# A change to a kernel

A Trainium2 kernel in raw Bass. Each change is traced through the code before it is run; then its result is given, and at the end why.

## The inputs

From the reference program:

~~~python
kernel_name = 'mk_prb_d1_jaxref_r4_fc8c6e'
_drawn_inputs = setup_inputs
def setup_inputs(seed: int=0):
    np.random.seed(seed)
    _w = jnp.asarray
    def _L0_attn_setup():
        import jax, jax.numpy as jnp
        import numpy as np
        H = 16
        D_IN = 512
        D_H = D_IN // H
        key = jax.random.key(seed)
        k1, k2, k3 = jax.random.split(key, 3)
        b, L = (2, 512)
        x = jax.random.normal(k1, (b, L, D_IN), dtype=jnp.float32)
        W_qkv = jax.random.normal(k2, (3 * D_IN, D_IN), dtype=jnp.float32) * D_IN ** (-0.5)
        W_o = jax.random.normal(k3, (D_IN, D_IN), dtype=jnp.float32) * D_IN ** (-0.5)
        return {'x': x, 'W_qkv': W_qkv, 'W_o': W_o}
    _L0_attn_in = _L0_attn_setup()
    def _L0_ffn_setup():
        import jax, jax.numpy as jnp
        import numpy as np
        EPS = 1e-06
        Q_B = 128.0
        def layer_norm(x):
            mean = jnp.mean(x, axis=-1, keepdims=True)
            var = jnp.var(x, axis=-1, keepdims=True)
            return (x - mean) / jnp.sqrt(var + EPS)
        def absmax_quant(x):
            gamma = jnp.max(jnp.abs(x), axis=-1, keepdims=True)
            x_hat = jnp.clip(x * Q_B / gamma, -Q_B + EPS, Q_B - EPS)
            return x_hat * gamma / Q_B
        def ternarize_weights(w):
            gamma = jnp.mean(jnp.abs(w))
            return jnp.sign(jnp.round(w / (gamma + EPS))) * gamma
        def bitlinear(x, w):
            xn = layer_norm(x)
            x_hat = xn + jax.lax.stop_gradient(absmax_quant(xn) - xn)
            w_hat = w + jax.lax.stop_gradient(ternarize_weights(w) - w)
            return jnp.einsum('bsd,od->bso', x_hat, w_hat)
        key = jax.random.key(seed)
        k1, k2, k3 = jax.random.split(key, 3)
        B, S, D = (4, 512, 512)
        x = jax.random.normal(k1, (B, S, D), dtype=jnp.float32)
        w_fc = jax.random.normal(k2, (4 * D, D), dtype=jnp.float32) / np.sqrt(D)
        w_proj = jax.random.normal(k3, (D, 4 * D), dtype=jnp.float32) / np.sqrt(4 * D)
        return {'x': x, 'w_fc': w_fc, 'w_proj': w_proj}
    _L0_ffn_in = _L0_ffn_setup()
    _d = {'L0_attn_x': _L0_attn_in['x'], 'L0_attn_W_qkv': _L0_attn_in['W_qkv'], 'L0_attn_W_o': _L0_attn_in['W_o'], 'L0_ffn_w_fc': _L0_ffn_in['w_fc'], 'L0_ffn_w_proj': _L0_ffn_in['w_proj']}
    _x0 = _d['L0_attn_x']
    _d['L0_attn_x'] = jax.random.normal(jax.random.fold_in(jax.random.key(seed), 1), (8, 1024, 512), dtype=_x0.dtype)
    del _x0
    return _d
def setup_inputs(seed=0):
    import zlib
    import numpy as np
    out = dict(_drawn_inputs(seed))
    spreads = {}
    factors = {}
    for name, (base, spread) in spreads.items():
        noise = np.random.default_rng([zlib.crc32(name.encode()), seed]).standard_normal(out[name].shape)
        drawn = base * np.exp(spread * noise) if base else spread * noise
        out[name] = jnp.asarray(drawn.astype(out[name].dtype))
    for name, factor in factors.items():
        out[name] = (out[name] * factor).astype(out[name].dtype)
    return out
~~~

## The kernel

This version passes the check below. Parts that the changes do not touch are left out, as marked.

~~~python
from contextlib import ExitStack
import concourse.bass as bass
from concourse import mybir
F32 = mybir.dt.float32
F32R = mybir.dt.float32r
F16 = mybir.dt.float16
ALU = mybir.AluOpType
ACT = mybir.ActivationFunctionType
AX = mybir.AxisListType
P = 128
B, L, D = 8, 1024, 512
H, DH = 16, 32
F = 4 * D
E3 = 3 * D
CD = D // P
CF = F // P
# ... lines 17 to 19 left out
BANK = 512
# ... lines 21 to 24 left out
HG = 4
GROUPS = B * H // HG
KT_N = L // P
UNITS = 2 * KT_N
STACK = 3 * DH
AUG = STACK + 2
HEAD = L * DH
POOLED = 6
def lin(g, k, c=0):
    if isinstance(g, int):
        return k * g + c
    r, a, o = g
    return r * (a * k) + (o * k + c)
def shift(g, d):
    return g + d if isinstance(g, int) else (g[0], g[1], g[2] + d)
def wait(eng, sem, value):
    if not isinstance(value, int) or value > 0:
        eng.wait_ge(sem, value)
def weight_stage(nc, W_qkv, W_o, w_fc, w_proj, keep):
    n_w = F * D
    with ExitStack() as ctx:
        sb = lambda name, shape, dt=F32: ctx.enter_context(nc.sbuf_tensor(name, shape, dt))
        sem = lambda name: ctx.enter_context(nc.semaphore(name))
        wqkv = sb("wqkv_rows", [P, 12, D])
        wo = sb("wo_rows", [P, 4, D])
        wfc = sb("wfc_rows", [P, CF, D])
        wproj = sb("wproj_rows", [P, CD, F])
        t1 = sb("ternary_fc_rows", [P, CF, D], F16)
        t2 = sb("ternary_proj_rows", [P, CD, F], F16)
        id32 = keep["id32"]
        id16 = sb("id16", [P, P], F16)
        ones16 = sb("ones16", [P, P], F16)
        part = sb("per_partition", [P, 4])
        total = sb("over_partitions", [P, 4])
        thr = sb("thresholds", [P, 6])
        ps = ctx.enter_context(nc.psum_tensor("weight_psum", [P, 4, BANK], F32))
        ps16 = ctx.enter_context(nc.psum_tensor("weight_psum16", [P, 3, 2 * BANK], F16))
        psw = ctx.enter_context(nc.psum_tensor("colsum_psum", [P, BANK], F32))
        ld = {k: sem(f"loaded_{k}") for k in ("qkv", "fc", "o", "proj")}
        ident, parts, reduced, step = sem("ident"), sem("parts"), sem("reduced"), sem("vector_step")
# ... lines 65 to 73 left out
        def _(sp):
# ... lines 75 to 79 left out
        def _(pool):
            nc.gpsimd.memset(id32[:], 0.0)
            nc.gpsimd.memset(id16[:], 0.0).then_inc(ident, 1)
            pool.wait_ge(ident, 1)
            for m in (id32, id16):
                nc.gpsimd.affine_select(out=m[:], in_=m[:], compare_op=ALU.not_equal, fill=1.0, base=0,
                                        pattern=[[-1, P]], channel_multiplier=1).then_inc(ident, 1)
            for k, value in enumerate((-0.5, EPS_LN, EPS_BIT)):
                nc.gpsimd.memset(keep["powers"][:, 4 * k:4 * k + 4], value)
            nc.gpsimd.memset(ones16[:], 1.0)
            nc.gpsimd.memset(keep["ones32"][:], 1.0).then_inc(ident, 1)
            for k, op in enumerate((bass.bass_isa.ReduceOp.max, bass.bass_isa.ReduceOp.add, bass.bass_isa.ReduceOp.add)):
                pool.wait_ge(parts, k + 1)
                nc.gpsimd.partition_all_reduce(total[:, k:k + 1], part[:, k:k + 1], P, op).then_inc(reduced, 1)
        @block.vector
        def _(dve):
            count = [0]
            def link(ins):
                count[0] += 1
                ins.then_inc(step, 1)
                dve.wait_ge(step, count[0])
            dve.wait_ge(ld["qkv"], 16)
            nc.vector.tensor_reduce(part[:, 0:1], wqkv[:], axis=AX.XY, op=ALU.max,
                                    apply_absolute_value=True).then_inc(parts, 1)
# ... lines 104 to 107 left out
            def low_parts():
                for u, (c, j) in enumerate(u32):
# ... lines 110 to 113 left out
            def ternary(k, name, rows, out, thr0, gamma):
                dve.wait_ge(ld[name], 16)
                flat = rows[:].rearrange("p a b -> p (a b)")
                nc.vector.tensor_reduce(part[:, k:k + 1], rows[:], axis=AX.XY, op=ALU.add,
                                        apply_absolute_value=True).then_inc(parts, 1)
# ... lines 119 to 139 left out
        def _(pe):
            pe.wait_ge(ident, 4)
            pe.wait_ge(ld["qkv"], 16)
            for u, (c, j) in enumerate(u32):
                wait(pe, free32, u - 3)
                for r in range(4):
                    last = nc.tensor.transpose(ps[:, u % 4, r * P:(r + 1) * P],
                                               wqkv[:, 4 * j + r, c * P:(c + 1) * P], id32[:])
                last.then_inc(full32, 1)
            def unit16(u, tiles):
                wait(pe, out16, u - 2)
                for r, tile in enumerate(tiles):
                    last = nc.tensor.transpose(ps16[:, u % 3, r * P:(r + 1) * P], tile, id16[:])
                last.then_inc(full16, 1)
# ... lines 154 to 162 left out
            for c in range(CD):
                for r in range(4):
                    last = nc.tensor.transpose(ps[:, c, r * P:(r + 1) * P], wo[:, r, c * P:(c + 1) * P], id32[:])
                last.then_inc(wo_full, 1)
            pe.wait_ge(out16, 16 + CF)
            for f in range(CF):
                last = nc.tensor.matmul(psw[:], ones16[:], keep["t2T"][:, f, :], start=(f == 0), stop=(f == CF - 1))
            last.then_inc(cs_full, 1)
        @block.scalar
        def _(act):
            act.wait_ge(scaled, 1)
            for u, (c, j) in enumerate(u32):
# ... lines 175 to 184 left out
def token_stage(nc, x, qkv_dram, yx_dram, keep):
# ... lines 186 to 188 left out
    with ExitStack() as ctx:
        sb = lambda name, shape, dt=F32: ctx.enter_context(nc.sbuf_tensor(name, shape, dt))
        sem = lambda name: ctx.enter_context(nc.semaphore(name))
        xs = sb("x_rows", [P, 2, 4, D])
        x2 = sb("x_normed", [P, 4, D])
# ... lines 194 to 202 left out
        cen = sb("centred", [P, D])
# ... lines 204 to 208 left out
        psA = ctx.enter_context(nc.psum_tensor("psA", [P, 4, BANK], F32))
        psB = ctx.enter_context(nc.psum_tensor("psB", [P, 2, BANK], F32))
        psC = ctx.enter_context(nc.psum_tensor("psC", [P, 2, BANK], F32))
# ... lines 212 to 215 left out
        x2_ready, t_full, xh_ready, xl_ready = sem("x2_ready"), sem("t_full"), sem("xh_ready"), sem("xl_ready")
        a_full, g_ready, sq_ready = sem("a_full"), sem("g_ready"), sem("sq_ready")
# ... lines 218 to 235 left out
        def turn(t, k):
            return k * (t // 2) if isinstance(t, int) else t[0] * k + (t[2] // 2) * k
        def at(t):
            return t if isinstance(t, int) else t[0] * t[1] + t[2]
        @block.sync
        def _(sp):
            sp.dma_start(xs[:, 0], x_v[0]).then_inc(x_loaded[0], 16)
            def body(t, s, has_next):
                if has_next:
                    nxt = shift(t, 1)
                    wait(sp, y_stored[1 - s], turn(nxt, 16))
                    sp.dma_start(xs[:, 1 - s], x_v[at(nxt)]).then_inc(x_loaded[1 - s], 16)
# ... lines 248 to 257 left out
        def _(pool):
# ... lines 259 to 276 left out
            def body(t, s, has_next):
                if has_next:
                    norm(shift(t, 1), 1 - s)
                for j in range(1, UNITS1):
                    pool.wait_ge(g_ready, lin(t, UNITS1, j + 1))
                    if j == 1:
                        wait(pool, st_full, lin(t, 1))
# ... lines 284 to 292 left out
        def _(dve):
            def stats(t, s):
                dve.wait_ge(x_loaded[s], turn(t, 16) + 16)
                for i in range(4):
                    last = nc.vector.bn_stats(bn[:, i, :], xs[:, s, i, :])
                last.then_inc(bn_done, 1)
                dve.wait_ge(bn_done, lin(t, 1, 1))
                nc.vector.memset(sm[:, 7, 0:1], 0.0)
                for i in range(4):
                    last = nc.vector.bn_aggr(mv[:, i, :], bn[:, i, :])
                last.then_inc(mv_ready, 1)
            def normed(t, s):
                dve.wait_ge(pool_step, lin(t, PS, PS))
                dve.wait_ge(mv_ready, lin(t, 1, 1))
                wait(dve, t_full, lin(t, 4))
                for i in range(4):
                    last = nc.vector.tensor_scalar(x2[:, i, :], xs[:, s, i, :], mv[:, i, 0:1], sm[:, 6, i:i + 1],
                                                   ALU.subtract, ALU.mult)
                last.then_inc(x2_ready, 1)
# ... lines 312 to 316 left out
            def add_square(t, j):
                dve.wait_ge(sq_ready, lin(t, UNITS1, j + 1))
                if j == 1:
                    wait(dve, st_full, lin(t, 1))
# ... lines 321 to 324 left out
            def body(t, s, has_next):
                if has_next:
                    stats(shift(t, 1), 1 - s)
                wait(dve, y_full, lin(t, 4))
                for j in range(UNITS1):
                    dve.wait_ge(g_ready, lin(t, UNITS1, j + 1))
                    pair = slice(2 * j, 2 * j + 2)
                    gj = g[:, j % 4, :].rearrange("p (a b) -> p a b", a=2)
                    nc.vector.tensor_scalar(hh[:, pair, :], gj, S["inv1"], None, ALU.mult).then_inc(hh_ready, 1)
# ... lines 334 to 336 left out
                    nc.vector.scalar_tensor_tensor(hl[:, pair, :], gj, S["inv1"], hh[:, pair, :],
                                                   ALU.mult, ALU.subtract).then_inc(hl_ready, 1)
                    if j == 4 and has_next:
                        normed(shift(t, 1), 1 - s)
                add_square(t, UNITS1 - 1)
                if has_next:
                    low(shift(t, 1), 1 - s)
# ... lines 344 to 362 left out
                for i in range(4):
# ... lines 364 to 366 left out
                    else:
                        wait(dve, y_ready, lin(t, 4))
# ... lines 369 to 378 left out
        def _(act):
            def high(t, s):
                for c in range(CD):
                    act.wait_ge(t_full, lin(t, 4, c + 1))
                    nc.scalar.copy(xh[:, s, c, :], psC[:, (1 - s + c) % 2, :]).then_inc(xh_ready, 1)
            def square(t, j):
# ... lines 385 to 387 left out
                else:
                    wait(act, sq_added, lin(t, last_adds))
                nc.scalar.activation(sq[:, j % 2, :], g[:, j % 4, :], ACT.Square).then_inc(sq_ready, 1)
            def body(t, s, has_next):
                for j in range(UNITS1):
                    act.wait_ge(a_full, lin(t, UNITS1, j + 1))
# ... lines 394 to 396 left out
                    else:
                        wait(act, hl_ready, lin(t, UNITS1, j - 3))
                        wait(act, g_added, lin(t, last_adds, j - 3))
# ... lines 400 to 404 left out
                for u in range(12):
                    i, third = divmod(u, THIRDS)
                    if u == 6 and has_next:
                        high(shift(t, 1), 1 - s)
                    act.wait_ge(b_full, lin(t, 12, u + 1))
                    if third == 0:
                        wait(act, qkv_stored[i % 2], lin(t, 32, 16 * (i // 2)))
# ... lines 412 to 417 left out
        def _(pe):
            def transposes(t, s, first=False):
                pe.wait_ge(x2_ready, lin(t, 1, 1))
                for c in range(CD):
                    if c >= 2:
                        pe.wait_ge(xl_ready, lin(t, 4, c - 1))
                    elif not first:
                        wait(pe, cen_ready, lin(t, 4, c - 5))
                    for i in range(4):
                        last = nc.tensor.transpose(psC[:, (1 - s + c) % 2, i * P:(i + 1) * P],
                                                   x2[:, i, c * P:(c + 1) * P], keep["id32"][:])
                    last.then_inc(t_full, 1)
            def body(t, s, has_next):
                pe.wait_ge(xl_ready, lin(t, 4, 4))
                for j in range(UNITS1):
                    wait(pe, g_ready, lin(t, UNITS1, j - 1))
                    for b in range(2):
                        f = 2 * j + b
                        for c in range(CD):
                            w = keep["t1T"][:, c, f * P:(f + 1) * P]
                            for k, xx in enumerate((xh, xl)):
                                last = nc.tensor.matmul(psA[:, 2 * (j % 2) + b, :], w, xx[:, s, c, :],
                                                        start=(c == 0 and k == 0), stop=(c == CD - 1 and k == 1))
                    last.then_inc(a_full, 1)
                for u in range(12):
                    i, third = divmod(u, THIRDS)
                    if u == 6 and has_next:
                        transposes(shift(t, 1), 1 - s)
                    wait(pe, b_out, lin(t, 12, u - 1))
                    cols = slice(third * BANK, (third + 1) * BANK)
                    terms = [(xx, ww, c) for c in range(CD) for xx, ww in ((xh, "wh"), (xh, "wl"), (xl, "wh"))]
                    for k, (xx, ww, c) in enumerate(terms):
                        last = nc.tensor.matmul(psB[:, u % 2, :], xx[:, s, c, i * P:(i + 1) * P], keep[ww][:, c, cols],
                                                start=(k == 0), stop=(k == len(terms) - 1))
                    last.then_inc(b_full, 1)
                pe.wait_ge(g_added, lin(t, last_adds, last_adds))
                pe.wait_ge(sq_added, lin(t, last_adds, last_adds))
                if has_next:
                    pe.wait_ge(xl_ready, lin(t, 4, 8))
                else:
                    pe.wait_ge(cen_ready, lin(t, 4))
                for q, acc in enumerate((gacc, sqacc)):
                    for i in range(4):
                        for b in range(2):
                            last = nc.tensor.matmul(psC[:, (s + 4) % 2, 4 * q + i:4 * q + i + 1],
                                                    acc[:, b * BANK + i * P:b * BANK + (i + 1) * P],
                                                    keep["ones32"][:, 0:1], start=(b == 0), stop=(b == 1))
                last.then_inc(st_full, 1)
                pe.wait_ge(hl_ready, lin(t, UNITS1, UNITS1))
                for i in range(4):
                    if i == 1:
                        pe.wait_ge(st_out, lin(t, 1, 1))
                    elif i >= 2:
                        pe.wait_ge(cen_ready, lin(t, 4, i - 1))
                    for f in range(CF):
                        for k, h in enumerate((hh, hl)):
                            last = nc.tensor.matmul(psC[:, (s + 5 + i) % 2, :], h[:, f, i * P:(i + 1) * P],
                                                    keep["t2T"][:, f, :], start=(f == 0 and k == 0),
                                                    stop=(f == CF - 1 and k == 1))
# ... lines 477 to 489 stand in the diff
    blocks = qkv_dram.rearrange("t e -> (t e)").rearrange("(m h p x) -> m p h x", h=HG, p=P, x=HEAD // P)
    with ExitStack() as ctx:
        sb = lambda name, shape, dt=F32: ctx.enter_context(nc.sbuf_tensor(name, shape, dt))
        sem = lambda name: ctx.enter_context(nc.semaphore(name))
        qn = sb("q_rows", [P, HG, KT_N, DH])
        kn = sb("k_rows", [P, HG, KT_N, DH])
        v = sb("v_rows", [P, 2, HG, KT_N, DH])
        qs = sb("q_stack", [P, 2, KT_N, 3, DH])
        ks = sb("k_stack", [P, 2, KT_N, 3, DH])
        qT = sb("q_stackT", [P, 2, HG, L], F32R)
        kT = sb("k_stackT", [P, 2, HG, L], F32R)
        pr = sb("probs", [P, 8, HG, BANK])
        acc = sb("probs_sum", [P, 2, HG, BANK])
        oraw = sb("out_raw", [P, 2, BANK])
        rden = sb("inverse_denominators", [P, BANK])
        on = sb("out_normed", [P, 2, BANK])
        mx = sb("half_maxima", [P, HG, KT_N, 2])
        nm = sb("negated_maxima", [P, 2, KT_N])
        au = sb("maxima_parts", [P, 2, 2, KT_N])
        rows = sb("maxima_rows", [2 * KT_N, 2, P])
        psX = ctx.enter_context(nc.psum_tensor("scores_for_maxima", [P, 2, BANK], F32))
        psS = ctx.enter_context(nc.psum_tensor("scores", [P, 2, 2, BANK], F32))
        psO = ctx.enter_context(nc.psum_tensor("outputs", [P, BANK], F32))
        psM = ctx.enter_context(nc.psum_tensor("misc", [P, BANK], F32))
        qk_loaded, v_loaded = sem("qk_loaded"), [sem("v_loaded0"), sem("v_loaded1")]
        ones_set = sem("ones_set")
        hi_ready, lo_ready = sem("hi_ready"), sem("lo_ready")
        t_full, t_out = sem("stacks_transposed"), sem("stacksT_ready")
        x_full, max_done, aug_step = sem("max_scores_full"), sem("max_done"), sem("maxima_step")
        a_full, rows_ready = sem("maxima_transposed"), sem("maxima_rows_ready")
        aug_loaded = [sem(f"maxima_loaded{h}") for h in range(HG)]
        s_full, exp_done, pv_done = sem("scores_full"), sem("exp_done"), sem("pv_done")
        added = sem("probs_added")
        d_full, d_out, oraw_out, on_ready = sem("den_full"), sem("den_out"), sem("out_raw_ready"), sem("out_normed_ready")
        ot_stored = [sem("ot_stored0"), sem("ot_stored1")]
        block = ctx.enter_context(nc.Block())
        def slot(g):
            return g % 2 if isinstance(g, int) else g[2] % 2
        def turn(g, k):
            return k * (g // 2) if isinstance(g, int) else g[0] * k + (g[2] // 2) * k
        def at(g):
            return g if isinstance(g, int) else g[0] * g[1] + g[2]
        def groups(eng, body):
            body(-1, False, True)
            body(0, True, True)
            with eng.Fori(0, (GROUPS - 4) // 2) as m:
                body((m, 2, 1), True, True)
                body((m, 2, 2), True, True)
# ... lines 538 to 543 stand in the diff
                    if (e[0] != "D" and nxt) or (e[0] == "D" and cur and not (e[1] and first))]
        def freed(g, e):
            if e[0] == "T":
                return t_out, lin(shift(g, 1), 4 * HG, 4 * e[1] + e[2] + 1)
            if e[0] == "A":
                return rows_ready, lin(shift(g, 1), HG, e[1] + 1)
            return d_out, lin(shift(g, -e[1]), 2, e[2] + 1)
        @block.sync
        def _(sp):
            def load_block(dst, g, section):
                group = at(g)
                return sp.dma_start(dst.rearrange("p h i d -> p h (i d)"), blocks[group + (group // 4) * 8 + 4 * section])
            def load_qk(g):
                wait(sp, lo_ready, lin(g, 2 * HG))
                load_block(qn[:], g, 0).then_inc(qk_loaded, 16)
                load_block(kn[:], g, 1).then_inc(qk_loaded, 16)
            def load_maxima(g, h):
                sp.wait_ge(rows_ready, lin(g, HG, h + 1))
                sp.dma_start(qT[STACK:AUG, slot(g), h, :].bitcast(F32).rearrange("a (i c) -> a i c", c=P),
                             rows[:, h % 2, :]).then_inc(aug_loaded[h], 16)
            def store_ot(g, hf):
                sp.wait_ge(on_ready, lin(g, 2, hf + 1))
                sp.dma_start(ot_dram[at(g)][hf], on[:, hf, :]).then_inc(ot_stored[hf], 16)
            def body(g, cur, nxt):
                n = shift(g, 1)
                if nxt:
                    wait(sp, pv_done, lin(g, UNITS))
                    load_block(v[:, slot(n)], n, 2).then_inc(v_loaded[slot(n)], 16)
                for w in range(UNITS):
                    for e in misc(g, w, cur, nxt):
                        if e[0] == "A":
# ... lines 575 to 581 stand in the diff
            store_ot(GROUPS - 1, 1)
            for hf in range(2):
                sp.wait_ge(ot_stored[hf], 16 * GROUPS)
        @block.gpsimd
        def _(pool):
            nc.gpsimd.memset(qT[96:P, :, :, :].bitcast(F32), 0.0)
            nc.gpsimd.memset(kT[96:P, :, :, :].bitcast(F32), 1.0).then_inc(ones_set, 1)
            def body(g, cur, nxt):
                if not cur:
                    return
                for hf in range(2):
                    wait(pool, d_full, lin(g, 2, hf - 1))
                    for j in range(1, POOLED):
                        pool.wait_ge(exp_done, lin(g, 2 * UNITS, 2 * (8 * hf + j) + 2))
                        if j > 1:
                            pool.wait_ge(added, lin(g, 2 * (POOLED - 1), (POOLED - 1) * hf + j - 1))
                        nc.gpsimd.tensor_tensor(acc[:, hf], pr[:, 0] if j == 1 else acc[:, hf], pr[:, j],
                                                ALU.add).then_inc(added, 1)
            groups(pool, body)
        @block.scalar
        def _(act):
            def build(g, h):
                act.wait_ge(qk_loaded, lin(g, 32, 32))
                wait(act, t_full, lin(g, 4 * HG, 4 * h - 4))
                for src, dst, step in ((kn, ks, 2), (qn, qs, 1)):
                    hi = dst[:, h % 2].bitcast(F32R)[:, :, 0:step + 1:step, :]
                    nc.scalar.copy(hi, src[:, h].unsqueeze(2).to_broadcast([P, KT_N, 2, DH])).then_inc(hi_ready, 1)
            def exp(g, w, hp):
                act.wait_ge(s_full, lin(g, 2 * UNITS, 2 * w + hp + 1))
                if hp == 0:
                    j, q = w % 8, w // 8 - 1
                    wait(act, pv_done, lin(g, UNITS, w - 7))
                    if j < POOLED:
                        wait(act, added, lin(g, 2 * (POOLED - 1), (POOLED - 1) * q + max(j, 1)))
                    else:
                        wait(act, d_full, lin(g, 2, q + 1))
                nc.scalar.activation(pr[:, w % 8, 2 * hp:2 * hp + 2, :], psS[:, hp], ACT.Exp,
                                     scale=scale).then_inc(exp_done, 1)
            def evacuate(g, h, q):
                act.wait_ge(t_full, lin(g, 4 * HG, 4 * h + q + 1))
                dst = (kT, qT)[q // 2]
                nc.scalar.copy(dst[0:STACK, slot(g), h, (q % 2) * BANK:(q % 2 + 1) * BANK],
                               psM[0:STACK, :]).then_inc(t_out, 1)
            def out_raw(g, hf):
                act.wait_ge(pv_done, lin(g, UNITS, 8 * hf + 8))
                wait(act, on_ready, lin(g, 2, hf - 1))
                nc.scalar.copy(oraw[:, hf, :], psO[:]).then_inc(oraw_out, 1)
            def body(g, cur, nxt):
# ... lines 630 to 637 stand in the diff
                        evacuate(n, e[1], e[2])
                    if cur:
# ... lines 640 to 652 stand in the diff
        def _(dve):
            def build(g, h):
                for k, (src, dst, hi, lo) in enumerate(((kn, ks, 0, 1), (qn, qs, 0, 2))):
                    dve.wait_ge(hi_ready, lin(g, 2 * HG, 2 * h + k + 1))
                    nc.vector.tensor_tensor(dst[:, h % 2].bitcast(F32R)[:, :, lo, :], src[:, h], dst[:, h % 2, :, hi, :],
                                            ALU.subtract).then_inc(lo_ready, 1)
            def maximum(g, r):
                dve.wait_ge(x_full, lin(g, per_head * HG, r + 1))
                h, t, kh = r // per_head, r % per_head // 2, r % 2
                nc.vector.tensor_reduce(mx[:, h, t, kh:kh + 1], psX[:, r % 2, :], axis=AX.X, op=ALU.max).then_inc(max_done, 1)
            def split_maxima(g, h):
                dve.wait_ge(max_done, lin(g, per_head * HG, per_head * (h + 1)))
                wait(dve, a_full, lin(g, HG, h - 1))
                nc.vector.tensor_reduce(nm[:, h % 2, :], mx[:, h], axis=AX.X, op=ALU.max, negate=True).then_inc(aug_step, 1)
                dve.wait_ge(aug_step, lin(g, 3 * HG, 3 * h + 1))
                nc.vector.tensor_copy(au[:, h % 2, 0, :].bitcast(F32R), nm[:, h % 2, :]).then_inc(aug_step, 1)
                dve.wait_ge(aug_step, lin(g, 3 * HG, 3 * h + 2))
                nc.vector.tensor_tensor(au[:, h % 2, 1, :].bitcast(F32R), nm[:, h % 2, :], au[:, h % 2, 0, :],
                                        ALU.subtract).then_inc(aug_step, 1)
            def copy_rows(g, h):
                dve.wait_ge(a_full, lin(g, HG, h + 1))
                wait(dve, aug_loaded[h % 2 + 2 * (1 - h // 2)], lin(g, 16, 16 * (h // 2)))
                nc.vector.tensor_copy(rows[:, h % 2, :], psM[0:2 * KT_N, 0:P]).then_inc(rows_ready, 1)
            def normalise(g, hf):
                dve.wait_ge(d_full, lin(g, 2, hf + 1))
                wait(dve, on_ready, lin(g, 2, hf))
                nc.vector.reciprocal(rden[:], psM[:]).then_inc(d_out, 1)
                dve.wait_ge(d_out, lin(g, 2, hf + 1))
                dve.wait_ge(oraw_out, lin(g, 2, hf + 1))
                wait(dve, ot_stored[hf], lin(g, 16))
                nc.vector.tensor_tensor(on[:, hf, :], oraw[:, hf, :], rden[:], ALU.mult).then_inc(on_ready, 1)
            def body(g, cur, nxt):
# ... lines 685 to 709 stand in the diff
        def _(pe):
            def scores(g, w, hp):
                hf, i = divmod(w, KT_N)
                wait(pe, exp_done, lin(g, 2 * UNITS, 2 * w + hp - 1))
                if w == 0:
                    if hp == 0:
                        pe.wait_ge(t_out, lin(g, 4 * HG, 4 * HG))
                    for h in (2 * hp, 2 * hp + 1):
                        pe.wait_ge(aug_loaded[h], lin(g, 16, 16))
                for k in range(2):
                    h = 2 * hp + k
# ... lines 721 to 737 stand in the diff
                    pe.wait_ge(t_out, lin(g, 4 * HG, 4 * h + 4))
# ... lines 739 to 811 stand in the diff
    out_v = out.rearrange("b (p f i) d -> b f p i d", p=P, f=2, i=4)
    with ExitStack() as ctx:
        sb = lambda name, shape, dt=F32: ctx.enter_context(nc.sbuf_tensor(name, shape, dt))
        sem = lambda name: ctx.enter_context(nc.semaphore(name))
        ot = sb("attention_out", [P, 2, HG, BANK])
        y = sb("x_plus_ffn", [P, 2, 4, D])
        ps = ctx.enter_context(nc.psum_tensor("projected", [P, 4, BANK], F32))
        loaded = [sem("ot_loaded0"), sem("ot_loaded1")]
        y_loaded = [sem("y_loaded0"), sem("y_loaded1")]
        stored = [sem("out_stored0"), sem("out_stored1")]
        full, summed = sem("projection_full"), sem("summed")
        block = ctx.enter_context(nc.Block())
        @block.sync
        def _(sp):
            def load(b, f, k):
                sp.dma_start(ot[:, f], ot_v[b][f]).then_inc(loaded[f], 16)
                sp.dma_start(y[:, f], yx_v[b][f]).then_inc(y_loaded[f], 16)
            load(0, 0, 0)
            load(0, 1, 0)
            with sp.Fori(1, B) as b:
                for f in range(2):
                    sp.wait_ge(summed, b * 8 + (4 * f - 4))
                    sp.dma_start(out_v[b - 1][f], y[:, f]).then_inc(stored[f], 16)
                    sp.dma_start(ot[:, f], ot_v[b][f]).then_inc(loaded[f], 16)
                    sp.wait_ge(stored[f], b * 16)
                    sp.dma_start(y[:, f], yx_v[b][f]).then_inc(y_loaded[f], 16)
            for f in range(2):
                sp.wait_ge(summed, 8 * B - 4 + 4 * f)
                sp.dma_start(out_v[B - 1][f], y[:, f]).then_inc(stored[f], 16)
            for f in range(2):
                sp.wait_ge(stored[f], 16 * B)
        @block.tensor
        def _(pe):
            def body(b):
                for f in range(2):
                    pe.wait_ge(loaded[f], lin(b, 16, 16))
                    for i in range(4):
                        wait(pe, summed, lin(b, 8, 4 * f + i - 3))
                        for c in range(CD):
                            last = nc.tensor.matmul(ps[:, i, :], ot[:, f, c, i * P:(i + 1) * P], keep["woT"][:, c, :],
                                                    start=(c == 0), stop=(c == CD - 1))
                        last.then_inc(full, 1)
# ... lines 854 to 857 left out
        def _(dve):
# ... lines 859 to 864 left out
def build(nc, x, W_qkv, W_o, w_fc, w_proj, out):
    qkv_dram = nc.dram_tensor("qkv_scratch", (B * L, E3), F32).ap()
    yx_dram = nc.dram_tensor("x_plus_ffn_scratch", (B * L, D), F32).ap()
    ot_dram = nc.dram_tensor("attention_scratch", (GROUPS, 2, P, BANK), F32).ap()
    with ExitStack() as ctx:
        sb = lambda name, shape, dt=F32: ctx.enter_context(nc.sbuf_tensor(name, shape, dt))
        keep = {
            "id32": sb("id32", [P, P]), "ones32": sb("ones32", [P, 32]), "powers": sb("powers_and_epsilons", [P, 12]),
            "woT": sb("woT", [P, CD, D]),
        }
        scalars = sb("scalars", [P, 8])
        names = ("scale", "unscale", "gamma1", "gamma2", "inv1", "ninv1", "gamma12")
        keep["scal"] = {k: scalars[:, j:j + 1] for j, k in enumerate(names)}
        with ExitStack() as weights:
            wsb = lambda name, shape, dt: weights.enter_context(nc.sbuf_tensor(name, shape, dt))
            keep["wh"] = wsb("wqkvT_hi", [P, CD, E3], F16)
            keep["wl"] = wsb("wqkvT_lo", [P, CD, E3], F16)
            keep["t1T"] = wsb("ternary_fcT", [P, CD, F], F16)
            keep["t2T"] = wsb("ternary_projT", [P, CF, D], F16)
            keep["colsum"] = wsb("ternary_proj_sums", [P, D], F32)
            weight_stage(nc, W_qkv, W_o, w_fc, w_proj, keep)
            token_stage(nc, x.rearrange("b l d -> (b l) d"), qkv_dram, yx_dram, keep)
        attention_stage(nc, qkv_dram, ot_dram, keep)
        output_stage(nc, ot_dram, yx_dram, out, keep)
_INS = ["L0_attn_x", "L0_attn_W_qkv", "L0_attn_W_o", "L0_ffn_w_fc", "L0_ffn_w_proj"]
def kernel(**inputs):
# ... lines 891 to 895 left out
    for name in _INS:
        a = np.ascontiguousarray(inputs[name])
        arrays[f"in_{name}"] = a
        args.append(nc.dram_tensor(f"in_{name}", a.shape, mybir.dt.from_np(a.dtype), kind="ExternalInput").ap())
    out = nc.dram_tensor("out_0", (B, L, D), F32, kind="ExternalOutput").ap()
    build(nc, *args, out)
    r = run_bass_kernel_spmd(nc, [arrays], core_ids=[0])
    return r.results[0]["out_0"]
~~~

## The check

Each version is built for the chip and then run in the instruction-level simulator with its race detector on. The run must end, and the outputs must be finite and agree with the reference within bounds. A version can fail by a data race, a semaphore race, a deadlock, NaN or inf, wrong values, a read of memory that it has not written, or a refusal by the build. The simulator fills memory that was never written with NaN and refuses most reads of bytes that still belong to an earlier tile.

## Change 1, to the kernel above

~~~diff
--- before.py
+++ after.py
@@ -477,13 +477,13 @@
                     last.then_inc(y_full, 1)
             transposes(0, 0, first=True)
             steps(pe, body)
-MISC = {1: [("T", 0, 0), ("T", 0, 1), ("T", 0, 2)], 2: [("T", 0, 3), ("D", 1, 1)],
-        3: [("T", 1, 0), ("T", 1, 1)], 4: [("T", 1, 2), ("T", 1, 3)],
-        5: [("T", 2, 0), ("T", 2, 1)], 6: [("T", 2, 2), ("T", 2, 3)],
-        7: [("A", 0), ("T", 3, 0)], 8: [("T", 3, 1), ("T", 3, 2)], 9: [("T", 3, 3)],
-        10: [("A", 1), ("D", 0, 0)], 12: [("A", 2)], 15: [("A", 3)]}
-MAXIMA = [0, 0, 0] + [6] * 9 + [5] * 2 + [0] * 2
-BUILD = {0: [0, 1], 3: [2], 5: [3]}
+MISC = {0: [("T", 0, 0), ("T", 0, 1), ("T", 0, 2), ("T", 0, 3)], 1: [("D", 1, 1)],
+        2: [("T", 1, 0), ("T", 1, 1)], 3: [("T", 1, 2), ("T", 1, 3)],
+        5: [("T", 2, 0), ("T", 2, 1), ("A", 0)], 6: [("T", 2, 2), ("T", 2, 3)],
+        7: [("T", 3, 0), ("T", 3, 1)], 8: [("T", 3, 2), ("T", 3, 3), ("A", 1)],
+        10: [("D", 0, 0)], 11: [("A", 2)], 14: [("A", 3)]}
+MAXIMA = [0] + [5] * 12 + [4] + [0] * 2
+BUILD = {1: (1, 2), 4: (1, 3), 8: (2, 0), 10: (2, 1)}
 def attention_stage(nc, qkv_dram, ot_dram, keep):
     per_head = 2 * KT_N
     scale = DH ** -0.5
@@ -538,6 +538,10 @@
             body(GROUPS - 3, True, True)
             body(GROUPS - 2, True, True)
             body(GROUPS - 1, True, False)
+        def builds(g, w, nxt):
+            ahead, h = BUILD.get(w, (0, 0))
+            last = isinstance(g, int) and g + ahead >= GROUPS
+            return (shift(g, ahead), h) if ahead and nxt and not last else None
         def misc(g, w, cur, nxt):
             first = isinstance(g, int) and g <= 0
             return [e for e in MISC.get(w, [])
@@ -575,7 +579,7 @@
                             load_maxima(n, e[1])
                         elif e[0] == "D":
                             store_ot(shift(g, -e[1]), e[2])
-                    if w == 6 and nxt and not (isinstance(g, int) and g == GROUPS - 2):
+                    if w == 5 and nxt and not (isinstance(g, int) and g == GROUPS - 2):
                         load_qk(shift(g, 2))
             load_qk(0)
             groups(sp, body)
@@ -630,8 +634,6 @@
                 n = shift(g, 1)
                 for w in range(UNITS):
                     stacks = [e for e in misc(g, w, cur, nxt) if e[0] == "T"]
-                    if nxt and w == 0:
-                        build(n, 0)
                     if cur:
                         exp(g, w, 0)
                     for e in stacks[:1]:
@@ -640,13 +642,14 @@
                         exp(g, w, 1)
                     for e in stacks[1:]:
                         evacuate(n, e[1], e[2])
-                    for h in BUILD.get(w, []) if nxt else []:
-                        if h:
-                            build(n, h)
+                    if builds(g, w, nxt):
+                        build(*builds(g, w, nxt))
                     if cur and w == 0 and not (isinstance(g, int) and g == 0):
                         out_raw(shift(g, -1), 1)
                     if cur and w == 8:
                         out_raw(g, 0)
+            build(0, 0)
+            build(0, 1)
             groups(act, body)
             out_raw(GROUPS - 1, 1)
         @block.vector
@@ -685,25 +688,22 @@
                 n = shift(g, 1)
                 r = 0
                 for w in range(UNITS):
-                    todo = MAXIMA[w] if nxt else 0
-                    entries = [e for e in misc(g, w, cur, nxt) if e[0] != "T"]
-                    for k in range(todo):
+                    for k in range(MAXIMA[w] if nxt else 0):
                         maximum(n, r)
                         r += 1
                         if r % per_head == 0:
                             split_maxima(n, r // per_head - 1)
-                        if k == 2:
-                            for e in entries[:1]:
-                                finish(g, e)
-                    for e in entries[1 if todo > 2 else 0:]:
+                    for e in misc(g, w, cur, nxt):
                         finish(g, e)
-                    for h in BUILD.get(w, []) if nxt else []:
-                        build(n, h)
+                    if builds(g, w, nxt):
+                        build(*builds(g, w, nxt))
             def finish(g, e):
                 if e[0] == "A":
                     copy_rows(shift(g, 1), e[1])
-                else:
+                elif e[0] == "D":
                     normalise(shift(g, -e[1]), e[2])
+            build(0, 0)
+            build(0, 1)
             groups(dve, body)
             normalise(GROUPS - 1, 1)
         @block.tensor
@@ -721,17 +721,19 @@
                     last = nc.tensor.matmul(psS[:, hp, k, :], kT[0:AUG, slot(g), h, i * P:(i + 1) * P],
                                             qT[0:AUG, slot(g), h, hf * BANK:(hf + 1) * BANK], start=True, stop=True)
                 last.then_inc(s_full, 1)
-            def outputs(g, w):
+            def outputs(g, w, pair):
                 hf, i = divmod(w, KT_N)
-                pe.wait_ge(exp_done, lin(g, 2 * UNITS, 2 * w + 2))
-                if w == 0:
-                    pe.wait_ge(v_loaded[slot(g)], turn(g, 16) + 16)
-                if i == 0:
-                    wait(pe, oraw_out, lin(g, 2, hf))
-                for h in range(HG):
+                if pair == 0:
+                    pe.wait_ge(exp_done, lin(g, 2 * UNITS, 2 * w + 2))
+                    if w == 0:
+                        pe.wait_ge(v_loaded[slot(g)], turn(g, 16) + 16)
+                    if i == 0:
+                        wait(pe, oraw_out, lin(g, 2, hf))
+                for h in (2 * pair, 2 * pair + 1):
                     last = nc.tensor.matmul(psO[32 * h:32 * h + 32, :], v[:, slot(g), h, i, :], pr[:, w % 8, h, :],
                                             start=(i == 0), stop=(i == KT_N - 1))
-                last.then_inc(pv_done, 1)
+                if pair == 1:
+                    last.then_inc(pv_done, 1)
             def max_scores(g, r):
                 h, t, kh = r // per_head, r % per_head // 2, r % 2
                 if r % per_head == 0:
@@ -739,73 +741,64 @@
                 wait(pe, max_done, lin(g, per_head * HG, r - 1))
                 nc.tensor.matmul(psX[:, r % 2, :], qT[0:STACK, slot(g), h, t * P:(t + 1) * P],
                                  kT[0:STACK, slot(g), h, kh * BANK:(kh + 1) * BANK], start=True, stop=True).then_inc(x_full, 1)
+            def transposes(g, h, q):
+                pe.wait_ge(lo_ready, lin(g, 2 * HG, 2 * h + q // 2 + 1))
+                src = (ks, qs)[q // 2][:, h % 2].rearrange("p i r d -> p i (r d)")
+                for k in range(4):
+                    last = nc.tensor.transpose(psM[0:STACK, k * P:(k + 1) * P], src[:, 4 * (q % 2) + k, :], keep["id32"][:])
+                last.then_inc(t_full, 1)
+            def maxima_rows(g, h):
+                pe.wait_ge(aug_step, lin(g, 3 * HG, 3 * h + 3))
+                nc.tensor.transpose(psM[0:2 * KT_N, 0:P], au[:, h % 2].rearrange("p a i -> p (a i)"),
+                                    keep["id32"][:]).then_inc(a_full, 1)
+            den_parts = KT_N - POOLED + 1
+            def denominators(g, hf, k):
+                if k == 0:
+                    pe.wait_ge(exp_done, lin(g, 2 * UNITS, UNITS * (hf + 1)))
+                part = pr[:, POOLED + k] if k < den_parts - 1 else acc[:, hf]
+                if k == den_parts - 1:
+                    pe.wait_ge(added, lin(g, 2 * (POOLED - 1), (POOLED - 1) * (hf + 1)))
+                for h in range(HG):
+                    last = nc.tensor.matmul(psM[32 * h:32 * h + 32, :], keep["ones32"][:, 0:32], part[:, h, :],
+                                            start=(k == 0), stop=(k == den_parts - 1))
+                if k == den_parts - 1:
+                    last.then_inc(d_full, 1)
             def entry(g, e, before):
-                n = shift(g, 1)
                 if before:
                     wait(pe, *before)
                 if e[0] == "T":
-                    _, h, q = e
-                    pe.wait_ge(lo_ready, lin(n, 2 * HG, 2 * h + q // 2 + 1))
-                    src = (ks, qs)[q // 2][:, h % 2].rearrange("p i r d -> p i (r d)")
-                    for k in range(4):
-                        last = nc.tensor.transpose(psM[0:STACK, k * P:(k + 1) * P], src[:, 4 * (q % 2) + k, :], keep["id32"][:])
-                    last.then_inc(t_full, 1)
+                    transposes(shift(g, 1), e[1], e[2])
                 elif e[0] == "A":
-                    h = e[1]
-                    pe.wait_ge(aug_step, lin(n, 3 * HG, 3 * h + 3))
-                    nc.tensor.transpose(psM[0:2 * KT_N, 0:P], au[:, h % 2].rearrange("p a i -> p (a i)"),
-                                        keep["id32"][:]).then_inc(a_full, 1)
+                    maxima_rows(shift(g, 1), e[1])
                 else:
-                    denominators(shift(g, -e[1]), e[2])
+                    denominators(shift(g, -e[1]), e[2], 0)
                 return freed(g, e)
-            def denominators(g, hf):
-                pe.wait_ge(exp_done, lin(g, 2 * UNITS, UNITS * (hf + 1)))
-                pe.wait_ge(added, lin(g, 2 * (POOLED - 1), (POOLED - 1) * (hf + 1)))
-                parts = [acc[:, hf]] + [pr[:, j] for j in range(POOLED, KT_N)]
-                for k, part in enumerate(parts):
-                    for h in range(HG):
-                        last = nc.tensor.matmul(psM[32 * h:32 * h + 32, :], keep["ones32"][:, 0:32], part[:, h, :],
-                                                start=(k == 0), stop=(k == len(parts) - 1))
-                last.then_inc(d_full, 1)
             def body(g, cur, nxt):
                 n = shift(g, 1)
-                before = None
-                if not (isinstance(g, int) and g < 0):
-                    before = freed(shift(g, -1), ("A", 3))
-                r = 0
+                first = isinstance(g, int) and g == 0
+                before = None if isinstance(g, int) and g < 0 else freed(shift(g, -1), ("A", 3))
                 for w in range(UNITS):
                     entries = misc(g, w, cur, nxt)
-                    if cur:
-                        scores(g, w, 0)
-                        scores(g, w, 1)
-                    for e in entries[:1]:
-                        before = entry(g, e, before)
-                    todo = MAXIMA[w] if nxt else 0
-                    for k in range(todo):
-                        max_scores(n, r)
-                        r += 1
-                        if k == 2:
-                            for e in entries[1:2]:
-                                before = entry(g, e, before)
-                            if cur:
-                                finish_unit(g, w)
-                    if todo <= 2:
-                        for e in entries[1:2]:
-                            before = entry(g, e, before)
-                        if cur:
-                            finish_unit(g, w)
-                    for e in entries[2:]:
-                        before = entry(g, e, before)
-            def finish_unit(g, w):
-                if w:
-                    outputs(g, w - 1)
-                elif not (isinstance(g, int) and g == 0):
-                    outputs(shift(g, -1), UNITS - 1)
+                    prev = (g, w - 1) if w else (shift(g, -1), UNITS - 1)
+                    begin, todo = sum(MAXIMA[:w]), MAXIMA[w] if nxt else 0
+                    for k in range(4):
+                        if cur and k < 2:
+                            scores(g, w, k)
+                        if cur and k >= 2 and (w or not first):
+                            outputs(*prev, k - 2)
+                        if k < len(entries):
+                            before = entry(g, entries[k], before)
+                        for r in range(begin + todo * k // 4, begin + todo * (k + 1) // 4):
+                            max_scores(n, r)
+                        if entries and entries[0][0] == "D" and 1 <= k < den_parts:
+                            denominators(shift(g, -entries[0][1]), entries[0][2], k)
             pe.wait_ge(ones_set, 1)
             groups(pe, body)
-            outputs(GROUPS - 1, UNITS - 1)
+            for pair in range(2):
+                outputs(GROUPS - 1, UNITS - 1, pair)
             wait(pe, *freed(GROUPS - 1, ("D", 0, 0)))
-            denominators(GROUPS - 1, 1)
+            for k in range(den_parts):
+                denominators(GROUPS - 1, 1, k)
 def output_stage(nc, ot_dram, yx_dram, out, keep):
     ot_v = ot_dram.rearrange("(b g) f p q -> b f p g q", g=HG)
     yx_v = yx_dram.rearrange("(b p f i) d -> b f p i d", p=P, f=2, i=4)
~~~

### Trace

1. The diff in order.
- MISC, MAXIMA and BUILD: new schedule for psM users, for maxima through psX, and for stack builds. BUILD now holds (ahead, head).
- `builds`: chooses the group and head and drops those past GROUPS (32).
- SP: `load_qk(shift(g, 2))` moves from w 6 to w 5 (qn, kn, qk_loaded).
- ACT: `build(n, 0)` at w 0 goes; `build(0, 0)` and `build(0, 1)` come before `groups`; others follow `builds` (ks, qs, hi_ready).
- DVE: the same builds; entries run after all maxima of a unit.
- PE `outputs`: split into pairs (psO, pv_done).
- PE entries: transposes, maxima_rows and three-part denominators (psM), with four quarters per unit.

2. Counts. MAXIMA is 0 + 12*5 + 4 + 0 + 0 = 64 over 16 units, and per_head*HG is 64. The quarters `todo * k // 4` for 5 are 0, 1, 2, 3, 5 and for 4 are 0 to 4, so every r is issued once, in order. T entries number 16 in order (0,0) to (3,3). The A order is 0 to 3. D runs (1,1) and then (0,0), giving d_full 2g and 2g+1. No unit has more than four entries, so `k < len(entries)` drops none.

3. Are builds in order? Body g does (g+1,2) at w1, (g+1,3) at w4, (g+2,0) at w8, (g+2,1) at w10. The prologue does (0,0) and (0,1); body -1 does (0,2), (0,3), (1,0), (1,1). lo_ready and hi_ready are monotone by head and group. Group 29 still builds (31,0) and (31,1); 30 skips ahead 2 and builds (31,2) and (31,3); 31 has nxt False. The loop has m 0 to 13, g at most 28, so the untested tuple case reaches at most group 30.

4. Can an early build overwrite a stack that PE still reads? ACT waits `t_full, lin(g, 4 * HG, 4 * h - 4)`. For (g+2,0) this is 16(g+1)+12: T(2,3) of group g+1, at w6, the last reader of slot 0. For (g+2,1) it is 16(g+2): T(3,3) at w8, and the build is at w10. For (n,2) it is 16n+4, T(0,3) at w0, built at w1. For (n,3), T(1,3) at w3, built at w4. DVE writes lo only behind hi_ready, so it is covered too. Each is met earlier in PE order.

5. Is qn or kn overwritten or read early? `load_qk(g+2)` waits lo_ready 8(g+2), meaning all heads of g+1, the last at w4. SP reaches it at w5 after load_maxima(n,0), which needs rows_ready from DVE w5. The consumer waits qk_loaded 32(g+2)+32 at w8. In body -1 the load of group 1 waits 8, all of group 0. Only whole loads are counted, as both previous DMAs have landed by then; closed.

6. Maxima against transposes. r=0 at w1 needs T(0,3), evacuated at w0. r=16 falls in w4 (15 to 19) and T(1,3) is w3. r=32 falls in w7 (30 to 34), T(2,3) w6. r=48 falls in w10 (45 to 49), T(3,3) w8. The splits fall at r=15 in w4, 31 in w7, 47 in w10 and 63 in w13; A entries stand at w5, w8, w11, w14, each later. split's a_full waits for h=2 and h=3 need A0 and A1, both past. psX bank r%2 waits max_done r-1, so the previous reader of that bank is done.

7. Does psM form a cycle or collision? Each entry first waits `before`. w0: T00 waits rows_ready 4g+4 (A3 of the previous body), then T01, T02, T03 each wait for ACT's t_out. ACT does exp 0, T00, exp 1, then T01 to T03. PE issues scores 0, T00, scores 1, T01, outputs pair 0, T02, pair 1, T03; exp 1 needs only scores 1, and outputs need exp of g-1 unit 15. No cycle. At w5, A0 stands in k=2 behind T21's evacuation; aug_step came from DVE w4. DVE's rows copy waits behind maximum 24, issued by PE in k=3 without needing the copy. T22 then waits rows_ready. w8 has the same form.

8. Denominators in parts: den_parts = 8-6+1 = 3. k=0 is entered through entry, k=1 and k=2 by the last `if`; w1 and w10 each hold D alone, so nothing else writes psM between. The parts are pr[6], pr[7], acc, with start on k 0 and stop on k 2. Does a matmul to psO or psX clear these bits? The Trainium skill's PSUM page limits the clear to the written bank and quadrants; those are other banks, and the four heads take four quadrants. k=2 waits added. d_full follows only the last part.

9. Is pr or acc overwritten between parts? exp at w6 and w7 waits d_full 2g, which is D(1,1) at w1; exp w14 waits 2g+1, D(0,0) at w10. Pool's acc[hf] waits d_full 2g+hf-1, the D that read it. D(1,1) needs added 10g, whose last add needs exp of unit 13. All waits point backwards.

10. outputs: pair 0 carries the exp_done, v_loaded and oraw_out waits, and pair 1 follows on PE. pv_done rises after pair 1 only; MATMULs complete in program order, as the skill's TensorE page states. At w0 of group g, outputs of (g-1,15) let ACT's out_raw(g-1,1) run; outputs(g,0) at w1 waits oraw_out 2g. normalise(g-1,1) at DVE w1 waits that out_raw from ACT w0. normalise(g,0) at w10 waits out_raw(g,0) at ACT w8, behind build(g+2,0), whose needs are SP w5 and PE w6.

11. Early evacuation at w0: does T00 of n overwrite kT still read by scores of g-1? Same slot. ACT waited s_full for (g-1,15,1) before, so PE's reads are complete. qT rows 96 and 97 get their DMA at w5 or later behind PE's A0, after those reads. In body -1, `pe.wait_ge(ones_set, 1)` precedes A0 and so that DMA.

12. Rows and SP: copy_rows h=0 waits aug_loaded[2] 16n, h=2 waits aug_loaded[0] 16n+16 (SP w5, used w11), h=3 aug_loaded[1] (SP w8, used w14). SP order is the v load after pv_done 16g (PE w0), store at w1, A0, load_qk, A1, store at w10, A2, A3. DVE w1 meets the store. Scores(g+1,0) wait the four aug_loaded. No SP wait needs a later SP item.

13. Ends. Group 0 drops D(1,1) and skips outputs of -1. Group 31 has only D entries, the first waiting rows_ready 128, reached in body 30. The tail runs outputs pairs 0 and 1, waits d_out 63, then denominators k 0 to 2; out_raw(31,1) and normalise(31,1) match. Operands keep their shapes and engines; no buffer is added.

14. No fault was found. The riskiest new access is ACT's `build` of group g+2 into ks and qs during body g; `wait(act, t_full, lin(g, 4 * HG, 4 * h - 4))` closes it, with lo_ready guarding qn and kn. Arithmetic changes only in the order of three denominator terms. The forecast is that the version passes.

Verdict before the run: it passes the check (chance of passing: 90 in 100).

### Result

The version passed the check.

## Why change 1 passed

A near version deadlocked:

~~~text
DeadlockException: Deadlock detected!
simulate(): machine quiescent with 6 timeline(s) still parked — deadlock:
  The program has branches, so an instruction said to be still to come may never run.
  Core 0: PE is stuck at I-11927 (EventSemaphore, just before kernel.py:742): stacksT_ready (Sem157) is 512 and must be >= 516. Everything found on this core that adds to it has run; ACT I-7125 (TensorCopy, kernel.py:627) is the last in program order.
  Core 0: PL is stuck at I-6058 (EventSemaphore, just before kernel.py:602): exp_done (Sem168) is 997 and must be >= 998. ACT I-7191 (Activation, kernel.py:622) would add 1, but ACT is stuck at it; 26 more instructions would add to it.
[cut]
~~~

From that version to this one (the hunks that bear on the fault; 2 others are left out):

~~~diff
--- before.py
+++ after.py
@@ -764,44 +764,37 @@
                 if k == den_parts - 1:
                     last.then_inc(d_full, 1)
-            def entry(g, e):
+            def entry(g, e, before):
+                if before:
+                    wait(pe, *before)
                 if e[0] == "T":
-                    return [lambda: transposes(shift(g, 1), e[1], e[2])]
-                if e[0] == "A":
-                    return [lambda: maxima_rows(shift(g, 1), e[1])]
-                return [lambda k=k: denominators(shift(g, -e[1]), e[2], k) for k in range(den_parts)]
+                    transposes(shift(g, 1), e[1], e[2])
+                elif e[0] == "A":
+                    maxima_rows(shift(g, 1), e[1])
+                else:
+                    denominators(shift(g, -e[1]), e[2], 0)
+                return freed(g, e)
             def body(g, cur, nxt):
                 n = shift(g, 1)
                 first = isinstance(g, int) and g == 0
                 before = None if isinstance(g, int) and g < 0 else freed(shift(g, -1), ("A", 3))
-                r = 0
                 for w in range(UNITS):
-                    extra = []
-                    for e in misc(g, w, cur, nxt):
-                        own = entry(g, e)
-                        if before:
-                            own[0] = lambda f=own[0], b=before: (wait(pe, *b), f())
-                        before = freed(g, e)
-                        extra.append(own)
-                    work = []
-                    if cur:
-                        prev = (g, w - 1) if w else (shift(g, -1), UNITS - 1)
-                        work = [lambda: scores(g, w, 0), lambda: scores(g, w, 1)]
-                        if w or not first:
-                            work += [lambda: outputs(*prev, (0,)), lambda: outputs(*prev, (1,))]
-                    stacks = [x for own in extra if len(own) == 1 for x in own]
-                    sums = [x for own in extra if len(own) > 1 for x in own]
-                    order = []
-                    for k in range(max(len(work), len(stacks))):
-                        order += work[k:k + 1] + stacks[k:k + 1]
-                    order += sums
-                    todo = MAXIMA[w] if nxt else 0
-                    for k, step in enumerate(order or [lambda: None]):
-                        step()
-                        while r < sum(MAXIMA[:w]) + todo * (k + 1) // max(len(order), 1):
+                    entries = misc(g, w, cur, nxt)
+                    prev = (g, w - 1) if w else (shift(g, -1), UNITS - 1)
+                    begin, todo = sum(MAXIMA[:w]), MAXIMA[w] if nxt else 0
+                    for k in range(4):
+                        if cur and k < 2:
+                            scores(g, w, k)
+                        if cur and k >= 2 and (w or not first):
+                            outputs(*prev, k - 2)
+                        if k < len(entries):
+                            before = entry(g, entries[k], before)
+                        for r in range(begin + todo * k // 4, begin + todo * (k + 1) // 4):
                             max_scores(n, r)
-                            r += 1
+                        if entries and entries[0][0] == "D" and 1 <= k < den_parts:
+                            denominators(shift(g, -entries[0][1]), entries[0][2], k)
             pe.wait_ge(ones_set, 1)
             groups(pe, body)
-            outputs(GROUPS - 1, UNITS - 1)
+            for pair in range(2):
+                outputs(GROUPS - 1, UNITS - 1, pair)
             wait(pe, *freed(GROUPS - 1, ("D", 0, 0)))
             for k in range(den_parts):
~~~

The easiest place to break is the last body, where `nxt` is False and `n` would be group 32. PE must issue no maxima there. `begin, todo = sum(MAXIMA[:w]), MAXIMA[w] if nxt else 0` makes `todo` 0, and `for r in range(begin + todo * k // 4, begin + todo * (k + 1) // 4)` is then empty whatever `begin` is.

The near version kept a running `r = 0` and used `while r < sum(MAXIMA[:w]) + todo * (k + 1) // max(len(order), 1)`. With `nxt` False the bound is still `sum(MAXIMA[:w])`: 0 at w 0 and w 1, but 5 at w 2. After `scores(31, 2, 0)` PE therefore issues `max_scores(32, 0)`, which waits for t_out at 16*32 + 4 = 516. Only 32 groups are evacuated, so t_out ends at 512.

The message fits exactly. PE had raised s_full to 31*32 + 5 = 997. ACT finished the matching exps (exp_done 997) and is stuck at the next one, which needs s_full 998. Pool's second add of the group needs exp_done 31*32 + 6 = 998.

The rule comes from the code and the message: a wait above the total of all increments never ends. The passing schedule also orders the transposes, evacuations, builds and row copies so that its waits point backwards.

On a chip. No chip run of this version is shown, and a pass in the simulator leaves that open.

The trace in hindsight. The forecast was right. Steps 3 to 12 close the buffer and ordering risks of the new schedule. Step 2 counts 64 maxima from 0 + 12*5 + 4 and gives the right quarters, but only for bodies with a next group. Step 13 covers the entries and outputs of group 31 and does not work out the maxima range with `nxt` False, which is where the near version hung. That range is empty in the printed code. The pass bears out the absence of a cycle around psM in step 7 and the build order in steps 3 and 4, as far as the simulator shows.

To carry over. When per-unit work is issued from a cumulative schedule, evaluate both bounds in the last body, where the todo count is 0 but the prefix sum is not. Compare the highest semaphore value waited for with the total of all increments.
